# A change to a kernel

A Trainium2 kernel in raw Bass. Each change is traced through the code before it is run; then its result is given, and at the end why.

## The inputs

From the reference program:

~~~python
kernel_name = 'mk_perceiver_d1_seqx_r2_2ac3cc'
~~~

The reference program's inputs, by name, type and shape:

~~~text
x: float32 [8, 64, 512]
ctx_1024: float32 [8, 512, 512]
L0_xattn_Wq: float32 [512, 512]
L0_xattn_bq: float32 [512]
L0_xattn_Wk: float32 [512, 512]
L0_xattn_bk: float32 [512]
L0_xattn_Wv: float32 [512, 512]
L0_xattn_bv: float32 [512]
L0_xattn_Wo: float32 [512, 512]
L0_xattn_bo: float32 [512]
L0_attn_w_qkv: float32 [512, 1536]
L0_attn_proj_matrix: float32 [16, 32, 128]
L0_attn_w_out: float32 [512, 512]
L0_attn_b_out: float32 [512]
L0_ffn_gate_w: float32 [16, 512]
L0_ffn_Wg: float32 [16, 1024, 512]
L0_ffn_Wu: float32 [16, 1024, 512]
L0_ffn_Wd: float32 [16, 512, 1024]
L0_ffn_Ws_g: float32 [1024, 512]
L0_ffn_Ws_u: float32 [1024, 512]
L0_ffn_Ws_d: float32 [512, 1024]
~~~

## The kernel

This version passes the check below. Parts that the changes do not touch are left out, as marked.

~~~python
from contextlib import ExitStack
import numpy as np
import concourse.bass as bass
from concourse import mybir
F32 = mybir.dt.float32
F32R = mybir.dt.float32r
U32 = mybir.dt.uint32
ALU = mybir.AluOpType
ACT = mybir.ActivationFunctionType
AX = mybir.AxisListType
P = 128
B, L, S, D = 8, 64, 512, 512
H, HD, FEAT = 16, 32, 128
E, CAP, FF = 16, 8, 1024
TOK = B * L
NT = TOK // P
KT = D // P
NS = S // P
NF = FF // P
HPT = P // HD
PAIRS = H // 2
SLOTS = B * CAP
KVW = 48
LGW = 96
EPS = 1e-5
BANK = 512
def perceiver_block(nc, x_d, ctx_d, wq_d, bq_d, wk_d, bk_d, wv_d, bv_d, wo_d, bo_d, wqkv_d, proj_d,
                    wout_d, bout_d, gate_d, wg_d, wu_d, wd_d, wsg_d, wsu_d, wsd_d, out_d):
    main = ExitStack()
    with main:
        def sb(stack, name, shape, dt=F32):
            return stack.enter_context(nc.sbuf_tensor(name, shape, dt))
        def sem(name):
            return main.enter_context(nc.semaphore(name))
# ... lines 35 to 91 left out
        moe = ExitStack()
        ws_g = sb(moe, "ws_g", [P, KT, FF])
        ws_u = sb(moe, "ws_u", [P, KT, FF])
        w_u0 = sb(moe, "w_u0", [P, KT, FF])
        w_d0 = sb(moe, "w_d0", [P, NF, D])
        ws_d = sb(moe, "ws_d", [P, NF, D])
        x_slot = sb(moe, "x_slot", [P, KT, E, SLOTS])
        router = ExitStack()
        gate = sb(router, "gate", [P, KT, LGW])
        router.close()
        eo = sb(moe, "eo", [P, D])
        give = sb(moe, "give", [P, B, L])
        route = ExitStack()
        xn_moe = sb(route, "xn_moe", [P, NT, D])
        pick = sb(route, "pick", [P, E, SLOTS])
        spread_i = sb(route, "spread_i", [P, E, SLOTS])
        route.close()
        eo_slot = sb(moe, "eo_slot", [P, B, D])
        hid = sb(moe, "hid", [P, 2, BANK])
        top = ExitStack()
        top_w = sb(top, "top_w", [E, B, CAP])
        top_i = sb(top, "top_i", [E, B, CAP], U32)
        top_f = sb(top, "top_f", [E, B, CAP])
        top.close()
        give_last = sb(moe, "give_last", [P, NT, P])
        give_last_T = eo[:].rearrange("p (t h s) -> p t h s", t=NT, h=2)
        late = ExitStack()
        spread_w = sb(late, "spread_w", [P, E, SLOTS])
        late.close()
        hid_T = sb(moe, "hid_T", [P, 2, KT, P])
# ... lines 122 to 125 left out
        linv = sb(moe, "linv", [P, NT])
        w_g0 = sb(moe, "w_g0", [P, KT, FF])
        w_g1 = sb(moe, "w_g1", [P, KT, FF])
        w_u1 = sb(moe, "w_u1", [P, KT, FF])
        w_d1 = sb(moe, "w_d1", [P, NF, D])
        w_g, w_u, w_d = (w_g0, w_g1), (w_u0, w_u1), (w_d0, w_d1)
        score_T = give[:].rearrange("p b l -> p (b l)")[0:E]
        moe.close()
        ps = main.enter_context(nc.psum_tensor("ps", [P, 8, BANK], F32))
        def bank(n):
            return ps[:, n, :]
        x_in, wq_in, wv_in, bias_in = (sem(f"{n}_in") for n in ("x", "wq", "wv", "bias"))
        wk_in = [sem(f"wk_in{dt}") for dt in range(KT)]
        ctx0_in = [sem(f"ctx0_in{dt}") for dt in range(KT)]
        ctx_in, wqkv_in, wo_in, wout_in, rows_in = (sem(f"{n}_in") for n in ("ctx", "wqkv", "wo", "wout", "rows"))
        proj_in, gate_in = sem("proj_in"), sem("gate_in")
        wg_in, wu_in, wd_in = ([sem(f"{n}_in{i}") for i in range(2)] for n in ("wg", "wu", "wd"))
        wsg_in, wsu_in, wsd_in = sem("wsg_in"), sem("wsu_in"), sem("wsd_in")
        consts = sem("consts")
        chain = sem("dve_chain")
        stats_done, std_done, xn_done = sem("stats_done"), sem("std_done"), sem("xn_done")
        xnT_ps, xnT_act, xnT_dve = sem("xnT_ps"), sem("xnT_act"), sem("xnT_dve")
        w_hi, w_split = sem("w_hi"), sem("w_split")
        ctx_hi_done, ctx_split = sem("ctx_hi_done"), sem("ctx_split")
        k_ps, k_done, v_ps, v_done = sem("k_ps"), sem("k_done"), sem("v_ps"), sem("v_done")
        q_ps, q_done, diag_done = sem("q_ps"), sem("q_done"), sem("diag_done")
        score_ps, max_done, exp_done, inv_done, prob_done = (
            sem("score_ps"), sem("max_done"), sem("exp_done"), sem("inv_done"), sem("prob_done"))
        pT_ps = sem("pT_ps")
        pT_done = [sem("pT_done_act"), sem("pT_done_dve")]
        o_ps, o_done = sem("o_ps"), sem("o_done")
        xbias_done, res_ps, x_done = sem("xbias_done"), sem("res_ps"), sem("x_done")
        qkv_ps, qkv_act, qkv_dve = sem("qkv_ps"), sem("qkv_act"), sem("qkv_dve")
        vbd_zero = sem("vbd_zero")
        feat_ps, fexp_done, frelu_done, feat_done = (
            sem("feat_ps"), sem("fexp_done"), sem("frelu_done"), sem("feat_done"))
        kv_ps, kv_done, att_ps, att_done = sem("kv_ps"), sem("kv_done"), sem("att_ps"), sem("att_done")
        attT_ps, attT_act, attT_dve = sem("attT_ps"), sem("attT_act"), sem("attT_dve")
        logit_ps, lsub_done, lexp_done, score_done = (
            sem("logit_ps"), sem("lsub_done"), sem("lexp_done"), sem("score_done"))
        scoreT_ps, spread_done, pick_ps, pick_done = (
            sem("scoreT_ps"), sem("spread_done"), sem("pick_ps"), sem("pick_done"))
        slot_ps, slot_act, slot_dve = sem("slot_ps"), sem("slot_act"), sem("slot_dve")
        give_ps, give_done, last_T_done = sem("give_ps"), sem("give_done"), sem("last_T_done")
        last_done = [sem("last_done_act"), sem("last_done_dve")]
        g_ps, u_ps, gelu_done, hid_done = sem("g_ps"), sem("u_ps"), sem("gelu_done"), sem("hid_done")
        hidT_ps, hidT_done, down_ps, half_done, eo_done = (
            sem("hidT_ps"), sem("hidT_done"), sem("down_ps"), sem("half_done"), sem("eo_done"))
        eo_sent = [sem(f"eo_sent{i}") for i in range(2)]
        sx_done = sem("sx_done")
        y_ps, y_done, out_sent = sem("y_ps"), sem("y_done"), sem("out_sent")
        PROJ, TRANS, AV, SCORE = (0, 1), (2, 3), 4, (5, 6, 7)
        LN_BANK, RES_BANK = (2, 4, 0), (0, 4)
        LIN_ORDER = [("k", 0), ("k", 1), ("kv", 0), ("k", 2), ("kv", 1), ("k", 3), ("kv", 2),
                     ("q", 0), ("kv", 3), ("q", 1), ("q", 2), ("att", 0, (0, 1)), ("q", 3),
                     ("att", 0, (2, 3)), ("att", 1, (0, 1, 2, 3))]
        QKV_BY = [("act",), ("dve",)] * 2 + [("act", "dve")] * 4 + [("act",), ("dve",)] * 2
        HALF, QUARTER = FF // 2, FF // 4
        SHARED = [("s", 0, 0, HALF), ("s", 0, HALF, HALF)]
        SHARED += [("s", t, q * QUARTER, QUARTER) for t in range(1, NT) for q in range(4)]
        ITEMS, REST = SHARED[:2], SHARED[2:]
        for e in range(E):
            ITEMS.append(("e", e))
            if 1 <= e <= len(SHARED) - 2:
                ITEMS.append(REST.pop(0))
        AT = {item: n for n, item in enumerate(ITEMS)}
        LAST = len(ITEMS) - 1
        def eo_rows(e):
            halves = slice(0, SLOTS), slice(SLOTS, P)
            return halves[e % 2], halves[1 - e % 2]
        def width(n):
            return ITEMS[n][3] if ITEMS[n][0] == "s" else BANK
        def shared_before(n):
            return sum(item[0] == "s" for item in ITEMS[:n])
        def qkv_count(n, who):
            return sum(who in by for by in QKV_BY[:n + 1])
        block = main.enter_context(nc.Block())
        @block.sync
        def _(sp):
            for dt in range(KT):
                sp.dma_start(k_T[:, 0, dt], wk_d[:, dt]).then_inc(wk_in[dt], 16)
                sp.dma_start(ctx_raw[:, dt], ctx_d[0, :, dt]).then_inc(ctx0_in[dt], 16)
            for tile, src in ((bias_k, bk_d), (bias_q, bq_d), (bias_v, bv_d)):
                sp.dma_start(tile[:], src).then_inc(bias_in, 16)
            sp.dma_start(x[:], x_d.rearrange("(t p) d -> p t d", p=P)).then_inc(x_in, 16)
            sp.dma_start(o_T[:], wq_d).then_inc(wq_in, 16)
            sp.dma_start(k_T[:, 1], wv_d).then_inc(wv_in, 16)
            sp.dma_start(bo_rows[:], bo_d.partition_broadcast(P)).then_inc(rows_in, 16)
            with sp.Fori(1, B) as b:
                sp.wait_ge(ctx_split, b + KT - 1)
                sp.dma_start(ctx_raw[:], ctx_d[b]).then_inc(ctx_in, 16)
            sp.dma_start(w_o[:], wo_d).then_inc(wo_in, 16)
            sp.dma_start(w_qkv[:], wqkv_d).then_inc(wqkv_in, 16)
            sp.wait_ge(x_done, NT)
            sp.dma_start(bout_rows[:], bout_d.partition_broadcast(P)).then_inc(rows_in, 16)
            sp.wait_ge(vbd_zero, 2)
            for hh in range(HPT):
                rows = slice(HD * hh, HD * (hh + 1))
                sp.dma_start(proj[rows, :, hh, :], proj_d[:, rows, :].rearrange("t p f -> p t f")).then_inc(proj_in, 16)
            sp.dma_start(w_out[:], wout_d).then_inc(wout_in, 16)
            sp.wait_ge(qkv_ps, 12)
            sp.wait_ge(xbias_done, 2 * NT)
            sp.dma_start(gate[:], gate_d).then_inc(gate_in, 16)
            sp.dma_start(ws_g[:], wsg_d).then_inc(wsg_in, 16)
            sp.dma_start(ws_u[:], wsu_d).then_inc(wsu_in, 16)
            sp.wait_ge(kv_ps, NT * KT)
            sp.dma_start(w_u0[:], wu_d[0]).then_inc(wu_in[0], 16)
            sp.dma_start(w_d0[:], wd_d[0]).then_inc(wd_in[0], 16)
            sp.dma_start(ws_d[:], wsd_d).then_inc(wsd_in, 16)
            sp.wait_ge(att_done, 2 * NT)
            sp.dma_start(w_g0[:], wg_d[0]).then_inc(wg_in[0], 16)
            for e in range(1, E):
                buf = e % 2
                if e == 2:
                    sp.wait_ge(x_done, 2 * NT)
                if e >= 2:
                    sp.wait_ge(g_ps, AT["e", e - 2] + 1)
                sp.dma_start(w_g[buf][:], wg_d[e]).then_inc(wg_in[buf], 16)
                if e >= 2:
                    sp.wait_ge(u_ps, AT["e", e - 2] + 1)
                sp.dma_start(w_u[buf][:], wu_d[e]).then_inc(wu_in[buf], 16)
                if e >= 2:
                    sp.wait_ge(down_ps, AT["e", e - 2] + 1)
                sp.dma_start(w_d[buf][:], wd_d[e]).then_inc(wd_in[buf], 16)
            for t in range(NT):
                sp.wait_ge(y_done, t + 1)
                sp.dma_start(out_d[P * t:P * (t + 1), :], x[:, t, :]).then_inc(out_sent, 16)
            sp.wait_ge(out_sent, 16 * NT)
        @block.gpsimd
        def _(pool):
            pool.memset(ident[:], 0.0).then_inc(consts, 1)
            pool.memset(ones[:], 1.0).then_inc(consts, 1)
            pool.memset(q_diag[:], 0.0).then_inc(consts, 1)
            pool.iota(iota_p[:], [[0, 1]], base=0, channel_multiplier=1,
                      allow_small_or_imprecise_dtypes=True).then_inc(consts, 1)
            pool.wait_ge(consts, 4)
            pool.affine_select(out=ident[:], in_=ident[:], compare_op=ALU.not_equal, fill=1.0, base=0,
                               pattern=[[-1, P]], channel_multiplier=1).then_inc(consts, 1)
            def build_diag(b):
                for hh in range(HPT):
                    rows = slice(HD * hh, HD * (hh + 1))
                    cols = slice(L * (hh % 2), L * (hh % 2 + 1))
                    pool.tensor_copy(q_diag[rows, :, hh // 2, cols],
                                     q_T[rows, :, bass.ds(b * L, L)]).then_inc(diag_done, 1)
            def add_row_bias(i, row_bias):
                pool.wait_ge(xn_done, NT * (i + 1))
                for t in range(NT):
                    pool.tensor_tensor(x[:, t, :], x[:, t, :], row_bias[:], ALU.add).then_inc(xbias_done, 1)
            pool.wait_ge(q_done, KT)
            build_diag(0)
            pool.wait_ge(rows_in, 16)
            pool.wait_ge(diag_done, HPT)
            add_row_bias(0, bo_rows)
            pool.wait_ge(xbias_done, NT)
            with pool.Fori(1, B) as b:
                pool.wait_ge(score_ps, b * PAIRS)
                build_diag(b)
            pool.wait_ge(x_done, NT)
            pool.memset(proj[:], 0.0).then_inc(vbd_zero, 1)
            pool.memset(v_bd[:], 0.0).then_inc(vbd_zero, 1)
            pool.wait_ge(vbd_zero, 2)
            for par in range(2):
                rows = slice(L * par, L * (par + 1))
                pool.memset(v_bd[rows, :, :, par, HD:HD + 1], 1.0).then_inc(vbd_zero, 1)
            pool.wait_ge(vbd_zero, 4)
            pool.wait_ge(rows_in, 32)
            add_row_bias(1, bout_rows)
            pool.wait_ge(x_done, 2 * NT)
            pool.memset(spread_i[:], 0.0).then_inc(consts, 1)
            pool.memset(spread_w[:], 0.0).then_inc(consts, 1)
            pool.wait_ge(logit_ps, 1)
            pool.memset(eo[:], 0.0).then_inc(consts, 1)
            for e in range(E - 1):
                pool.wait_ge(eo_done, e + 1)
                for b in range(B):
                    pool.dma_start(eo_slot[CAP * e:CAP * (e + 1), b, :],
                                   eo[SLOTS * (e % 2) + CAP * b:SLOTS * (e % 2) + CAP * (b + 1), :]).then_inc(eo_sent[e % 2], 16)
        @block.scalar
        def _(act):
            def ln_std(k, tiles=range(NT)):
                for t in tiles:
                    act.wait_ge(stats_done, NT * k + t + 1)
                    act.activation(std[:, t:t + 1], var_eps[:, t:t + 1], ACT.Sqrt).then_inc(std_done, 1)
            def ln_copy(k):
                for dt in (0, 2):
                    act.wait_ge(xnT_ps, KT * k + dt + 1)
                    act.copy(xn_T[:, dt, :], bank(LN_BANK[k] + dt)).then_inc(xnT_act, 1)
            def ctx_high(b, par):
                act.wait_ge(ctx_in, b * 16)
                act.copy(ctx_hi[:, par], ctx_raw[:]).then_inc(ctx_hi_done, 1)
            def first_high():
                for dt in range(KT):
                    act.wait_ge(wk_in[dt], 16)
                    act.copy(wk_hi[:, dt], k_T[:, 0, dt]).then_inc(w_hi, 1)
                    act.wait_ge(ctx0_in[dt], 16)
                    act.copy(ctx_hi[:, 0, dt], ctx_raw[:, dt]).then_inc(ctx_hi_done, 1)
            def v_out(b, par, st):
                act.wait_ge(v_ps, b * NS + st + 1)
                act.copy(v_s[:, par, st, :], bank(PROJ[st % 2])).then_inc(v_done, 1)
            def first_k_out(ht):
                act.wait_ge(k_ps, ht + 1)
                act.activation(k_T[:, 0, ht, :], bank(PROJ[ht % 2]), ACT.Identity, bias=bias_k[:, ht:ht + 1],
                               scale=1.0).then_inc(k_done, 1)
            def probs_T_out(b):
                for ht in range(KT):
                    act.wait_ge(pT_ps, b * PAIRS + 2 * ht + 1)
                    act.copy(probs_T[:, ht % 2, 0].rearrange("p s c -> p (s c)"), bank(TRANS[0])).then_inc(pT_done[0], 1)
            def values_and_exponents(b, par):
                for p in range(PAIRS):
                    if p % 2 == 0:
                        v_out(b, par, p // 2)
                    act.wait_ge(max_done, b * PAIRS + p + 1)
                    act.activation(probs[:, p, :], bank(SCORE[p % 3]), ACT.Exp, bias=neg_max[:, p:p + 1], scale=1.0,
                                   accum_out=row_sum[:, p:p + 1]).then_inc(exp_done, 1)
            first_high()
            act.wait_ge(bias_in, 48)
            act.wait_ge(w_split, KT)
            first_k_out(0)
            ln_std(0, (0, 1))
# ... lines 345 to 353 left out
            def step(b, par, more=True):
                if more:
                    ctx_high(b + 1, 1 - par)
                probs_T_out(b - 1)
                values_and_exponents(b, par)
# ... lines 359 to 363 left out
            ln_std(1)
            ln_copy(1)
            for n in range(12):
                if "act" not in QKV_BY[n]:
                    continue
                act.wait_ge(qkv_ps, n + 1)
                if n < 4:
                    act.copy(kl_T[:, n, :], bank(n % 4)).then_inc(qkv_act, 1)
                elif n < 8:
                    act.wait_ge(vbd_zero, 4)
                    act.copy(v_bd[0:L, n - 4, :, 0, 0:HD],
                             ps[0:L, n % 4, :].rearrange("p (h c) -> p h c", c=HD)).then_inc(qkv_act, 1)
                else:
                    act.copy(ql_T[:, n - 8, :], bank(n % 4)).then_inc(qkv_act, 1)
            u = w = 0
            for kind, i, *tiles in LIN_ORDER:
                if kind in "kq":
                    for _ in range(4):
                        act.wait_ge(feat_ps, u + 1)
                        if u >= 4:
                            act.wait_ge(feat_done, u - 3)
                        act.activation(exps[:, u % 4, :], bank(u % 3), ACT.Exp).then_inc(fexp_done, 1)
                        if u % 2 == 0:
                            act.activation(relus[:, u // 2 % 2, :], bank(u % 3), ACT.Relu).then_inc(frelu_done, 1)
                        u += 1
                elif kind == "kv":
                    for t in range(NT):
                        act.wait_ge(kv_ps, w + 1)
                        act.copy(kv[:, t, HPT * i:HPT * (i + 1), :],
                                 ps[:, 3 + w % 2, 0:HPT * 2 * KVW].rearrange("p (h c) -> p h c", h=HPT)).then_inc(kv_done, 1)
                        w += 1
            for dt in (0, 2):
                act.wait_ge(attT_ps, dt + 1)
                act.copy(att_T[:, dt, :], bank(dt)).then_inc(attT_act, 1)
            ln_std(2)
            ln_copy(2)
            act.wait_ge(lsub_done, 1)
            act.activation(logit[:], logit[:], ACT.Exp).then_inc(lexp_done, 1)
            def item_gelu(n):
                act.wait_ge(g_ps, n + 1)
                w = width(n)
                act.activation(hid[:, n % 2, 0:w], ps[:, 2 * (n % 2), 0:w], ACT.Gelu).then_inc(gelu_done, 1)
            def item_out(n):
                act.wait_ge(hidT_ps, n + 1)
                w = width(n)
                act.copy(hid_T[:, n % 2].rearrange("p j c -> p (j c)")[:, 0:w], ps[:, 4 + n % 2, 0:w]).then_inc(hidT_done, 1)
                if n == LAST:
                    act.wait_ge(down_ps, n + 1)
                    act.copy(hid[0:64, n % 2, :], ps[0:64, 6 + n % 2, :]).then_inc(last_done[0], 1)
                elif ITEMS[n][0] == "e":
                    e = ITEMS[n][1]
                    act.wait_ge(down_ps, n + 1)
                    if e >= 2:
                        act.wait_ge(eo_sent[e % 2], 16 * B * (e // 2))
                    mine, other = eo_rows(e)
                    act.copy(eo[mine, :], ps[other, 6 + n % 2, :]).then_inc(half_done, 1)
            item_gelu(0)
            item_gelu(1)
            for g in range(0, 2 * KT, 2):
                act.wait_ge(slot_ps, g + 1)
                act.copy(x_slot[:, g // 2, :, 0:32].rearrange("p e (t s) -> p t e s", t=2),
                         bank(5).rearrange("p (t e s) -> p t e s", t=2, e=E)).then_inc(slot_act, 1)
            item_out(0)
            for n in range(2, len(ITEMS)):
                item_gelu(n)
                item_out(n - 1)
            item_out(len(ITEMS) - 1)
        @block.vector
        def _(dve):
            links = [0]
            def link(ins):
                links[0] += 1
                ins.then_inc(chain, 1)
                dve.wait_ge(chain, links[0])
            def ln_stats(t):
                link(dve.bn_stats(stats[:, t, :], x[:, t, :]))
                link(dve.bn_aggr(mean_var[:, t, :], stats[:, t, :]))
                dve.tensor_scalar(var_eps[:, t:t + 1], mean_var[:, t, 1:2], EPS, None, ALU.add).then_inc(stats_done, 1)
            def ln_rows(k, t, xn):
                r, v, w = rstd[:, t:t + 1], var_eps[:, t:t + 1], newton[:, t:t + 1]
                dve.wait_ge(std_done, NT * k + t + 1)
                link(dve.reciprocal(r, std[:, t:t + 1]))
                link(dve.scalar_tensor_tensor(out=w, in0=r, scalar=r, in1=v, op0=ALU.mult, op1=ALU.mult))
                link(dve.tensor_scalar(w, w, -0.5, 1.5, ALU.mult, ALU.add))
                link(dve.tensor_tensor(r, r, w, ALU.mult))
                dve.tensor_scalar(xn[:, t, :], x[:, t, :], mean_var[:, t, 0:1], r,
                                  ALU.subtract, ALU.mult).then_inc(xn_done, 1)
            def residual_ln(k, xn):
                for t in range(NT):
                    if k:
                        dve.wait_ge(xbias_done, NT * (k - 1) + t + 1)
                        dve.wait_ge(res_ps, NT * (k - 1) + t + 1)
                        dve.tensor_tensor(x[:, t, :], bank(RES_BANK[k - 1] + t), x[:, t, :], ALU.add).then_inc(x_done, 1)
                        dve.wait_ge(x_done, NT * (k - 1) + t + 1)
                    ln_stats(t)
                    if t:
                        ln_rows(k, t - 1, xn)
                ln_rows(k, NT - 1, xn)
            def ln_copy(k):
                for dt in (1, 3):
                    dve.wait_ge(xnT_ps, KT * k + dt + 1)
                    dve.tensor_copy(xn_T[:, dt, :], bank(LN_BANK[k] + dt)).then_inc(xnT_dve, 1)
            def ctx_low(b, par):
                dve.wait_ge(ctx_hi_done, b + KT)
                dve.tensor_tensor(ctx_lo[:, par], ctx_raw[:], ctx_hi[:, par].bitcast(F32),
                                  ALU.subtract).then_inc(ctx_split, 1)
            def w_low(n, lo, raw, hi):
                dve.wait_ge(w_hi, n)
                dve.tensor_tensor(lo, raw, hi.bitcast(F32), ALU.subtract).then_inc(w_split, 1)
            def first_low():
                for dt in range(KT):
                    w_low(dt + 1, wk_lo[:, dt], k_T[:, 0, dt], wk_hi[:, dt])
                    dve.wait_ge(ctx_hi_done, dt + 1)
                    dve.tensor_tensor(ctx_lo[:, 0, dt], ctx_raw[:, dt], ctx_hi[:, 0, dt].bitcast(F32),
                                      ALU.subtract).then_inc(ctx_split, 1)
            def k_out(b, par):
                for ht in range(KT):
                    dve.wait_ge(k_ps, b * KT + ht + 1)
                    dve.tensor_scalar(k_T[:, par, ht, :], bank(PROJ[ht % 2]), bias_k[:, ht:ht + 1], None,
                                      ALU.add).then_inc(k_done, 1)
            def probs_T_out(b):
                for ht in range(KT):
                    dve.wait_ge(pT_ps, b * PAIRS + 2 * ht + 2)
                    dve.tensor_copy(probs_T[:, ht % 2, 1].rearrange("p s c -> p (s c)"), bank(TRANS[1])).then_inc(pT_done[1], 1)
            def o_out(b):
                dve.wait_ge(o_ps, b * KT + KT)
                for hh in range(HPT):
                    rows = slice(HD * hh, HD * (hh + 1))
                    cols = slice(L * (hh % 2), L * (hh % 2 + 1))
                    dve.tensor_tensor(o_T[rows, :, bass.ds(b * L, L)],
                                      bank(AV).rearrange("p (t c) -> p t c", t=KT)[rows, :, cols],
                                      bias_v[rows, :].unsqueeze(2).to_broadcast([HD, KT, L]), ALU.add).then_inc(o_done, 1)
            def normalise(b, p):
                dve.wait_ge(exp_done, b * PAIRS + p + 1)
                dve.reciprocal(row_inv[:, p:p + 1], row_sum[:, p:p + 1]).then_inc(inv_done, 1)
                dve.wait_ge(inv_done, b * PAIRS + p + 1)
                dve.tensor_scalar(probs[:, p, :], probs[:, p, :], row_inv[:, p:p + 1], None,
                                  ALU.mult).then_inc(prob_done, 1)
            def softmax(b):
                for p in range(PAIRS):
                    dve.wait_ge(score_ps, b * PAIRS + p + 1)
                    dve.tensor_reduce(neg_max[:, p:p + 1], bank(SCORE[p % 3]), AX.X, ALU.max,
                                      negate=True).then_inc(max_done, 1)
                    if p:
                        normalise(b, p - 1)
                normalise(b, PAIRS - 1)
# ... lines 510 to 521 left out
            def step(b, par, more=True):
                k_out(b, par)
                probs_T_out(b - 1)
                o_out(b - 1)
                if more:
                    ctx_low(b + 1, 1 - par)
                softmax(b)
# ... lines 529 to 536 left out
            for n in range(12):
# ... lines 538 to 540 left out
                if n < 4:
                    dve.tensor_copy(kl_T[:, n, :], bank(n % 4)).then_inc(qkv_dve, 1)
                elif n < 8:
                    dve.wait_ge(vbd_zero, 4)
                    dve.tensor_copy(v_bd[L:P, n - 4, :, 1, 0:HD],
                                    ps[L:P, n % 4, :].rearrange("p (h c) -> p h c", c=HD)).then_inc(qkv_dve, 1)
                else:
                    dve.tensor_copy(ql_T[:, n - 8, :], bank(n % 4)).then_inc(qkv_dve, 1)
            u = a = 0
            for kind, i, *tiles in LIN_ORDER:
                if kind in "kq":
                    for r in range(4):
                        dve.wait_ge(fexp_done, u + 1)
                        dst = k_feat[:, i % 2, r, :] if kind == "k" else q_feat[:, 4 * i + r, :]
                        if kind == "k" and i >= 2:
                            dve.wait_ge(kv_ps, NT * (i - 1))
                        if u % 2 == 0:
                            dve.wait_ge(frelu_done, u // 2 + 1)
                            dve.scalar_tensor_tensor(out=dst, in0=exps[:, u % 4, :], scalar=1.0,
                                                     in1=relus[:, u // 2 % 2, :], op0=ALU.min,
                                                     op1=ALU.add).then_inc(feat_done, 1)
                        else:
                            link(dve.tensor_scalar(exps[:, u % 4, :], exps[:, u % 4, :], 1.0, None, ALU.min))
                            dve.scalar_tensor_tensor(out=dst, in0=bank(u % 3), scalar=0.0, in1=exps[:, u % 4, :],
                                                     op0=ALU.max, op1=ALU.add).then_inc(feat_done, 1)
                        u += 1
                elif kind == "att":
                    for t in tiles[0]:
                        dve.wait_ge(att_ps, a + 1)
# ... lines 570 to 581 left out
            def over_experts(v):
                return v[:].unsqueeze(2).to_broadcast([P, NT, E])
            def item_hidden(n):
                dve.wait_ge(gelu_done, n + 1)
                dve.wait_ge(u_ps, n + 1)
                w = width(n)
                dve.tensor_tensor(hid[:, n % 2, 0:w], hid[:, n % 2, 0:w], ps[:, 2 * (n % 2) + 1, 0:w],
                                  ALU.mult).then_inc(hid_done, 1)
            def item_sum(n):
                kind, i = ITEMS[n][:2]
                if kind == "s":
                    if shared_before(n):
                        dve.wait_ge(sx_done, shared_before(n))
                    dve.wait_ge(down_ps, n + 1)
                    dve.tensor_tensor(x[:, i, :], bank(6 + n % 2), x[:, i, :], ALU.add).then_inc(sx_done, 1)
                elif n == LAST:
                    dve.wait_ge(down_ps, n + 1)
                    dve.tensor_copy(hid[64:P, n % 2, :], ps[64:P, 6 + n % 2, :]).then_inc(last_done[1], 1)
                else:
                    dve.wait_ge(half_done, i + 1)
                    mine, _ = eo_rows(i)
                    dve.tensor_tensor(eo[mine, :], ps[mine, 6 + n % 2, :], eo[mine, :], ALU.add).then_inc(eo_done, 1)
            dve.wait_ge(logit_ps, 1)
            got = ps[:, 6, 0:NT * LGW].rearrange("p (t c) -> p t c", t=NT)[:, :, 0:E]
# ... lines 606 to 619 left out
            link(dve.tensor_copy(top_f[:], top_i[:]))
            odd = top_f[:].rearrange("e (t u) c -> e t u c", u=2)[:, :, 1, :]
            link(dve.tensor_scalar(odd, odd, float(L), None, ALU.add))
            dve.wait_ge(consts, 7)
            own = ident[0:E, 0:E].unsqueeze(2).to_broadcast([E, E, SLOTS])
            for src, dst in ((top_f, spread_i), (top_w, spread_w)):
                flat = src[:].rearrange("e b c -> e (b c)").unsqueeze(1).to_broadcast([E, E, SLOTS])
                dve.tensor_tensor(dst[0:E], flat, own, ALU.mult).then_inc(spread_done, 1)
            item_hidden(0)
            pick2 = pick[:].rearrange("p e s -> p (e s)")
            for i in range(2):
                dve.wait_ge(pick_ps, i + 1)
                cols = slice(BANK * i, BANK * (i + 1))
                dve.tensor_scalar(pick2[:, cols], bank(4 + i), iota_p[:, 0:1], None, ALU.is_equal).then_inc(pick_done, 1)
            dve.wait_ge(pick_done, 2)
            for i in range(2):
                dve.wait_ge(pick_ps, i + 3)
                half_e = slice(E // 2 * i, E // 2 * (i + 1))
                dve.tensor_tensor(pick_w[:, :, half_e, :].rearrange("p b e c -> p e b c"),
                                  pick[:, half_e, :].rearrange("p e (b c) -> p e b c", b=B),
                                  bank(6 + i).rearrange("p (e b c) -> p e b c", e=E // 2, b=B), ALU.mult).then_inc(pick_done, 1)
            dve.wait_ge(pick_done, 4)
            dve.wait_ge(consts, 8)
            for t in range(NT):
                slots = slice(2 * CAP * t, 2 * CAP * (t + 1))
                src = pick_w[:, 2 * t:2 * t + 2, E - 1, :].unsqueeze(1).to_broadcast([P, 2, 2, CAP])
                dve.tensor_copy(give_last_T[:, t, :, slots].rearrange("p h (b c) -> p h b c", c=CAP), src).then_inc(last_T_done, 1)
            item_hidden(1)
            for g in range(1, 2 * KT, 2):
                dve.wait_ge(slot_ps, g + 1)
                dve.tensor_copy(x_slot[:, g // 2, :, 32:64].rearrange("p e (t s) -> p t e s", t=2),
                                bank(7).rearrange("p (t e s) -> p t e s", t=2, e=E)).then_inc(slot_dve, 1)
            item_sum(0)
            for i in range(2):
                dve.wait_ge(give_ps, i + 1)
                for par in range(2):
                    src = bank(5 + 2 * i).rearrange("p (b u l) -> p b u l", u=2, l=L).rearrange(
                        "p (t v) u l -> p t v u l", v=2)[:, :, par, par, :]
                    dst = give[:, 4 * i:4 * (i + 1), :].rearrange("p (t v) l -> p t v l", v=2)[:, :, par, :]
                    dve.tensor_copy(dst, src).then_inc(give_done, 1)
            dve.wait_ge(give_ps, 3)
            dve.tensor_copy(give_last[:].rearrange("p t c -> p (t c)"), bank(4)).then_inc(give_done, 1)
            for n in range(2, len(ITEMS)):
                item_hidden(n)
                item_sum(n - 1)
            item_sum(len(ITEMS) - 1)
            dve.wait_ge(sx_done, len(SHARED))
            for t in range(NT):
                dve.wait_ge(y_ps, t + 1)
                dve.tensor_tensor(x[:, t, :], bank(t), x[:, t, :], ALU.add).then_inc(y_done, 1)
        @block.tensor
        def _(pe):
            def ln_transpose(k, xn):
                for t in range(NT):
                    pe.wait_ge(xn_done, NT * k + t + 1)
                    for dt in range(KT):
                        ins = pe.transpose(ps[:, LN_BANK[k] + dt, P * t:P * (t + 1)], xn[:, t, P * dt:P * (dt + 1)],
                                           ident[:])
                        if t == NT - 1:
                            ins.then_inc(xnT_ps, 1)
            def xn_T_ready(k):
                pe.wait_ge(xnT_act, 2 * (k + 1))
                pe.wait_ge(xnT_dve, 2 * (k + 1))
            def product3(dst, lhs, rhs):
                (l_hi, l_lo), (r_hi, r_lo) = lhs, rhs
                for dt in range(KT):
                    for i, (a, c) in enumerate(((l_hi, r_hi), (l_hi, r_lo), (l_lo, r_hi))):
                        ins = pe.matmul(dst, a(dt), c(dt), start=(dt == 0 and i == 0), stop=(dt == KT - 1 and i == 2))
                return ins
            def project_k(b, par, first=False):
                pe.wait_ge(ctx_split, b + KT)
                for ht in range(KT):
                    if ht >= 2:
                        pe.wait_ge(k_done, b * KT + ht - 1)
                    elif not first:
                        pe.wait_ge(v_done, b * NS + ht - 1)
                    cols = slice(P * ht, P * (ht + 1))
                    product3(bank(PROJ[ht % 2]),
                             (lambda dt: wk_hi[:, dt, cols], lambda dt: wk_lo[:, dt, cols]),
                             (lambda dt: ctx_hi[:, par, dt, :], lambda dt: ctx_lo[:, par, dt, :])).then_inc(k_ps, 1)
            def project_v(b, par, st):
                if st >= 2:
                    pe.wait_ge(v_done, b * NS + st - 1)
                else:
                    pe.wait_ge(k_done, b * KT + st + 3)
                cols = slice(P * st, P * (st + 1))
                product3(bank(PROJ[st % 2]),
                         (lambda dt: ctx_hi[:, par, dt, cols], lambda dt: ctx_lo[:, par, dt, cols]),
                         (lambda dt: wv_hi[:, dt, :], lambda dt: wv_lo[:, dt, :])).then_inc(v_ps, 1)
            def values_and_scores(b, par, first=False):
                for p in range(PAIRS):
                    if p % 2 == 0:
                        project_v(b, par, p // 2)
                        pe.wait_ge(k_done, b * KT + p // 2 + 1)
                    if p == 0:
                        pe.wait_ge(diag_done, b * HPT + HPT)
                    if not (first and p < 3):
                        pe.wait_ge(exp_done, b * PAIRS + (p - 2 if p >= 3 else (-1, 0, -2)[p]))
                    pe.matmul(bank(SCORE[p % 3]), q_diag[:, p // 2, p % 2, :], k_T[:, par, p // 2, :],
                              start=True, stop=True).then_inc(score_ps, 1)
            def probs_transpose(b, ht):
                for pr in range(2):
                    pe.wait_ge(prob_done, b * PAIRS + 2 * ht + pr + 1)
                    if ht:
                        pe.wait_ge(pT_done[pr], b * KT + ht)
                    for st in range(NS):
                        ins = pe.transpose(ps[:, TRANS[pr], P * st:P * (st + 1)],
                                           probs[:, 2 * ht + pr, P * st:P * (st + 1)], ident[:])
                    ins.then_inc(pT_ps, 1)
            def attend(b, par, ht):
                for pr in range(2):
                    pe.wait_ge(pT_done[pr], b * KT + ht + 1)
                for st in range(NS):
                    for pr in range(2):
                        cols = slice(2 * HD * (2 * ht + pr), 2 * HD * (2 * ht + pr + 1))
                        ins = pe.matmul(ps[64 * pr:64 * (pr + 1), AV, P * ht:P * (ht + 1)], v_s[:, par, st, cols],
                                        probs_T[:, ht % 2, pr, st, :], start=(st == 0), stop=(st == NS - 1),
                                        skip_group_check=True)
                ins.then_inc(o_ps, 1)
            def attention(b, par):
                pe.wait_ge(v_done, b * NS + NS)
                probs_transpose(b, 0)
                for ht in range(1, KT):
                    probs_transpose(b, ht)
                    attend(b, par, ht - 1)
                attend(b, par, KT - 1)
# ... lines 746 to 758 left out
            def step(b, par):
                project_k(b, par)
                attention(b - 1, 1 - par)
                values_and_scores(b, par)
# ... lines 763 to 767 left out
            def residual(k, rows_T, w):
                for t in range(NT):
                    for dt in range(KT):
                        ins = pe.matmul(bank(RES_BANK[k] + t), rows_T[:, dt, P * t:P * (t + 1)], w[:, dt, :],
                                        start=(dt == 0), stop=(dt == KT - 1))
                    ins.then_inc(res_ps, 1)
# ... lines 774 to 779 left out
            def qkv_out(n):
                if "act" in QKV_BY[n]:
                    pe.wait_ge(qkv_act, qkv_count(n, "act"))
                if "dve" in QKV_BY[n]:
                    pe.wait_ge(qkv_dve, qkv_count(n, "dve"))
            for n in range(12):
                if n >= 4:
                    qkv_out(n - 4)
                for dt in range(KT):
                    if 4 <= n < 8:
                        t = n - 4
                        a, c = xn_T[:, dt, P * t:P * (t + 1)], w_qkv[:, dt, 2 * D:3 * D]
                    else:
                        at = D + P * n if n < 4 else P * (n - 8)
                        a, c = w_qkv[:, dt, at:at + P], xn_T[:, dt, :]
                    ins = pe.matmul(bank(n % 4), a, c, start=(dt == 0), stop=(dt == KT - 1))
# ... lines 796 to 800 left out
            for kind, i, *tiles in LIN_ORDER:
                if kind in "kq":
                    for r in range(4):
                        if u >= 3:
                            pe.wait_ge(feat_done, u - 2)
                        if kind == "k":
                            lhs, rhs = kl_T[:, i, P * r:P * (r + 1)], proj[:, i].rearrange("p h f -> p (h f)")
                        else:
                            lhs, rhs = proj[:, i, r, :], ql_T[:, i, :]
                        pe.matmul(bank(u % 3), lhs, rhs, start=True, stop=True).then_inc(feat_ps, 1)
                        u += 1
                elif kind == "kv":
                    for t in range(NT):
                        pe.wait_ge(feat_done, (4 * i + t if i < 4 else 0) + 1)
                        if w >= 2:
                            pe.wait_ge(kv_done, w - 1)
# ... lines 817 to 821 left out
                        w += 1
                else:
                    pe.wait_ge(kv_done, 8 * (i + 1))
                    pe.wait_ge(feat_done, 16 + 8 * (i + 1))
# ... lines 826 to 850 left out
            def item_up(n, weights, shared, off, in_, shared_in, done):
                dst = 2 * (n % 2) + off
                if ITEMS[n][0] == "e":
                    e = ITEMS[n][1]
                    pe.wait_ge(in_[e % 2], 16 * (e // 2 + 1))
                    for dt in range(KT):
                        for fh in range(2):
                            ins = pe.matmul(ps[64 * fh:64 * (fh + 1), dst, :], x_slot[:, dt, e, :],
                                            weights[e % 2][:, dt, BANK * fh:BANK * (fh + 1)],
                                            start=(dt == 0), stop=(dt == KT - 1), skip_group_check=True)
                else:
                    _, t, f, w = ITEMS[n]
                    pe.wait_ge(shared_in, 16)
                    for dt in range(KT):
                        ins = pe.matmul(ps[:, dst, 0:w], xn_T[:, dt, P * t:P * (t + 1)], shared[:, dt, f:f + w],
                                        start=(dt == 0), stop=(dt == KT - 1))
                ins.then_inc(done, 1)
            def item_gate(n):
                item_up(n, w_g, ws_g, 0, wg_in, wsg_in, g_ps)
            def item_value(n):
                item_up(n, w_u, ws_u, 1, wu_in, wsu_in, u_ps)
            def item_transpose(n):
                pe.wait_ge(hid_done, n + 1)
                for j in range(width(n) // P):
                    ins = pe.transpose(ps[:, 4 + n % 2, P * j:P * (j + 1)], hid[:, n % 2, P * j:P * (j + 1)], ident[:])
                ins.then_inc(hidT_ps, 1)
            def item_down(n):
                pe.wait_ge(hidT_done, n + 1)
                if ITEMS[n][0] == "e":
                    e = ITEMS[n][1]
                    pe.wait_ge(wd_in[e % 2], 16 * (e // 2 + 1))
                    for j in range(KT):
                        for fh in range(2):
                            ins = pe.matmul(ps[64 * fh:64 * (fh + 1), 6 + n % 2, :],
                                            hid_T[:, n % 2, j, 64 * fh:64 * (fh + 1)], w_d[e % 2][:, KT * fh + j, :],
                                            start=(j == 0), stop=(j == KT - 1), skip_group_check=True)
                else:
                    tiles = width(n) // P
                    pe.wait_ge(wsd_in, 16)
                    for j in range(tiles):
                        ins = pe.matmul(bank(6 + n % 2), hid_T[:, n % 2, j, :], ws_d[:, ITEMS[n][2] // P + j, :],
                                        start=(j == 0), stop=(j == tiles - 1))
                ins.then_inc(down_ps, 1)
            pe.wait_ge(gate_in, 16)
            for t in range(NT):
                for dt in range(KT):
                    ins = pe.matmul(ps[:, 6, LGW * t:LGW * (t + 1)], xn_T[:, dt, P * t:P * (t + 1)], gate[:, dt, :],
                                    start=(dt == 0), stop=(dt == KT - 1))
            ins.then_inc(logit_ps, 1)
            item_gate(0)
            pe.wait_ge(score_done, 1)
            for t in range(NT):
                ins = pe.transpose(ps[0:E, 7, P * t:P * (t + 1)], logit[:, t, :], ident[:])
            ins.then_inc(scoreT_ps, 1)
            item_value(0)
            item_gate(1)
            for k, (src, first) in enumerate(((spread_i, 4), (spread_w, 6))):
                pe.wait_ge(spread_done, k + 1)
                for i in range(2):
                    pe.matmul(bank(first + i), ones[:], src[:].rearrange("p e s -> p (e s)")[:, BANK * i:BANK * (i + 1)],
                              start=True, stop=True).then_inc(pick_ps, 1)
            item_value(1)
            pe.wait_ge(pick_done, 4)
            for g in range(2 * KT):
                if g >= 2:
                    pe.wait_ge(slot_dve if g % 2 else slot_act, g // 2)
                for i in range(2):
                    t = 2 * (g % 2) + i
                    ins = pe.matmul(ps[:, 5 + 2 * (g % 2), 256 * i:256 * (i + 1)], xn_moe[:, t, P * (g // 2):P * (g // 2 + 1)],
                                    pick[:, :, 2 * CAP * t:2 * CAP * (t + 1)], start=True, stop=True)
                ins.then_inc(slot_ps, 1)
            item_transpose(0)
            pe.wait_ge(slot_act, KT)
            pe.wait_ge(slot_dve, KT)
            item_gate(2)
            item_down(0)
            for b in range(B):
                ins = pe.transpose(ps[:, 5 + 2 * (b // 4), P * (b % 4):P * (b % 4 + 1)],
                                   pick_w[:, b].rearrange("p e c -> p (e c)"), ident[:])
                if b % 4 == 3:
                    ins.then_inc(give_ps, 1)
            pe.wait_ge(last_T_done, NT)
            for t in range(NT):
                ins = pe.transpose(ps[:, 4, P * t:P * (t + 1)], give_last_T[:, t].rearrange("p h s -> p (h s)"), ident[:])
            ins.then_inc(give_ps, 1)
            for n in range(2, len(ITEMS)):
                if n > 2:
                    item_gate(n)
                else:
                    pe.wait_ge(give_done, 5)
                item_transpose(n - 1)
                item_value(n)
                item_down(n - 1)
            item_transpose(len(ITEMS) - 1)
            item_down(len(ITEMS) - 1)
            for par in range(2):
                pe.wait_ge(eo_sent[par], 16 * B * ((E - par) // 2))
            sent = CAP * (E - 1)
            for b in range(B):
                rows = slice(L * (b % 2), L * (b % 2 + 1))
                pe.matmul(ps[rows, b // 2, :], give[0:sent, b, :], eo_slot[0:sent, b, :], start=True, stop=False,
                          skip_group_check=True)
            for part in range(2):
                pe.wait_ge(last_done[part], 1)
            for t in range(NT):
                pe.matmul(bank(t), give_last[:, t, :], hid[:, LAST % 2, :], start=False, stop=True,
                          skip_group_check=True).then_inc(y_ps, 1)
def rows_first(w, tiles):
    return np.ascontiguousarray(w.reshape(*w.shape[:-2], tiles, P, w.shape[-1]).swapaxes(-3, -2))
def kernel(**inputs):
    import concourse.bacc as bacc
    from concourse.bass_utils import run_bass_kernel_spmd
    a = {k: np.asarray(v) for k, v in inputs.items()}
    gate = np.zeros((D, LGW), np.float32)
    gate[:, :E] = a["L0_ffn_gate_w"].T
    arrays = {
        "x": np.ascontiguousarray(a["x"].reshape(TOK, D)),
        "ctx": rows_first(a["ctx_1024"].swapaxes(1, 2), KT),
        "wq": rows_first(a["L0_xattn_Wq"], KT),
        "bq": np.ascontiguousarray(a["L0_xattn_bq"].reshape(KT, P).T),
        "wk": rows_first(a["L0_xattn_Wk"], KT),
        "bk": np.ascontiguousarray(a["L0_xattn_bk"].reshape(KT, P).T),
        "wv": rows_first(a["L0_xattn_Wv"], KT),
        "bv": np.ascontiguousarray(a["L0_xattn_bv"].reshape(KT, P).T),
        "wo": rows_first(a["L0_xattn_Wo"], KT),
        "bo": a["L0_xattn_bo"],
        "wqkv": rows_first(a["L0_attn_w_qkv"], KT),
        "proj": np.ascontiguousarray(a["L0_attn_proj_matrix"].reshape(KT, HPT * HD, FEAT)),
        "wout": rows_first(a["L0_attn_w_out"], KT),
        "bout": a["L0_attn_b_out"],
        "gate": rows_first(gate, KT),
        "wg": rows_first(a["L0_ffn_Wg"].swapaxes(1, 2), KT),
        "wu": rows_first(a["L0_ffn_Wu"].swapaxes(1, 2), KT),
        "wd": rows_first(a["L0_ffn_Wd"].swapaxes(1, 2), NF),
        "wsg": rows_first(a["L0_ffn_Ws_g"].T, KT),
        "wsu": rows_first(a["L0_ffn_Ws_u"].T, KT),
        "wsd": rows_first(a["L0_ffn_Ws_d"].T, NF),
    }
    nc = bacc.Bacc("TRN2", target_bir_lowering=False, num_devices=1)
    args = [nc.dram_tensor(f"in_{k}", v.shape, mybir.dt.from_np(v.dtype), kind="ExternalInput").ap() for k, v in arrays.items()]
    out = nc.dram_tensor("out", (TOK, D), F32, kind="ExternalOutput").ap()
    perceiver_block(nc, *args, out)
    r = run_bass_kernel_spmd(nc, [{f"in_{k}": v for k, v in arrays.items()}], core_ids=[0])
    return r.results[0]["out"].reshape(B, L, D)
~~~

## The check

Each version is built for the chip and then run in the instruction-level simulator with its race detector on. The run must end, and the outputs must be finite and agree with the reference within bounds. A version can fail by a data race, a semaphore race, a deadlock, NaN or inf, wrong values, a read of memory that it has not written, or a refusal by the build. The simulator fills memory that was never written with NaN and refuses most reads of bytes that still belong to an earlier tile.

## Change 1, to the kernel above

~~~diff
--- before.py
+++ after.py
@@ -180,13 +180,12 @@
                      ("q", 0), ("kv", 3), ("q", 1), ("q", 2), ("att", 0, (0, 1)), ("q", 3),
                      ("att", 0, (2, 3)), ("att", 1, (0, 1, 2, 3))]
         QKV_BY = [("act",), ("dve",)] * 2 + [("act", "dve")] * 4 + [("act",), ("dve",)] * 2
-        HALF, QUARTER = FF // 2, FF // 4
-        SHARED = [("s", 0, 0, HALF), ("s", 0, HALF, HALF)]
-        SHARED += [("s", t, q * QUARTER, QUARTER) for t in range(1, NT) for q in range(4)]
+        QUARTER = FF // 4
+        SHARED = [("s", t, q * QUARTER, QUARTER) for t in range(NT) for q in range(4)]
         ITEMS, REST = SHARED[:2], SHARED[2:]
         for e in range(E):
             ITEMS.append(("e", e))
-            if 1 <= e <= len(SHARED) - 2:
+            if REST and e:
                 ITEMS.append(REST.pop(0))
         AT = {item: n for n, item in enumerate(ITEMS)}
         LAST = len(ITEMS) - 1
@@ -295,11 +294,6 @@
             pool.memset(spread_w[:], 0.0).then_inc(consts, 1)
             pool.wait_ge(logit_ps, 1)
             pool.memset(eo[:], 0.0).then_inc(consts, 1)
-            for e in range(E - 1):
-                pool.wait_ge(eo_done, e + 1)
-                for b in range(B):
-                    pool.dma_start(eo_slot[CAP * e:CAP * (e + 1), b, :],
-                                   eo[SLOTS * (e % 2) + CAP * b:SLOTS * (e % 2) + CAP * (b + 1), :]).then_inc(eo_sent[e % 2], 16)
         @block.scalar
         def _(act):
             def ln_std(k, tiles=range(NT)):
@@ -403,10 +397,20 @@
                 act.wait_ge(g_ps, n + 1)
                 w = width(n)
                 act.activation(hid[:, n % 2, 0:w], ps[:, 2 * (n % 2), 0:w], ACT.Gelu).then_inc(gelu_done, 1)
+            def send(n):
+                if ITEMS[n][0] == "s":
+                    return
+                e = ITEMS[n][1]
+                act.wait_ge(eo_done, e + 1)
+                for b in range(B):
+                    act.dma_start(eo_slot[CAP * e:CAP * (e + 1), b, :],
+                                  eo[SLOTS * (e % 2) + CAP * b:SLOTS * (e % 2) + CAP * (b + 1), :]).then_inc(eo_sent[e % 2], 16)
             def item_out(n):
                 act.wait_ge(hidT_ps, n + 1)
                 w = width(n)
                 act.copy(hid_T[:, n % 2].rearrange("p j c -> p (j c)")[:, 0:w], ps[:, 4 + n % 2, 0:w]).then_inc(hidT_done, 1)
+                if 0 < n < LAST:
+                    send(n - 1)
                 if n == LAST:
                     act.wait_ge(down_ps, n + 1)
                     act.copy(hid[0:64, n % 2, :], ps[0:64, 6 + n % 2, :]).then_inc(last_done[0], 1)
@@ -424,10 +428,13 @@
                 act.copy(x_slot[:, g // 2, :, 0:32].rearrange("p e (t s) -> p t e s", t=2),
                          bank(5).rearrange("p (t e s) -> p t e s", t=2, e=E)).then_inc(slot_act, 1)
             item_out(0)
-            for n in range(2, len(ITEMS)):
+            for n in range(2, LAST):
                 item_gelu(n)
                 item_out(n - 1)
-            item_out(len(ITEMS) - 1)
+            item_out(LAST - 1)
+            send(LAST - 1)
+            item_gelu(LAST)
+            item_out(LAST)
         @block.vector
         def _(dve):
             links = [0]
@@ -659,10 +666,12 @@
                     dve.tensor_copy(dst, src).then_inc(give_done, 1)
             dve.wait_ge(give_ps, 3)
             dve.tensor_copy(give_last[:].rearrange("p t c -> p (t c)"), bank(4)).then_inc(give_done, 1)
-            for n in range(2, len(ITEMS)):
+            for n in range(2, LAST):
                 item_hidden(n)
                 item_sum(n - 1)
-            item_sum(len(ITEMS) - 1)
+            item_sum(LAST - 1)
+            item_hidden(LAST)
+            item_sum(LAST)
             dve.wait_ge(sx_done, len(SHARED))
             for t in range(NT):
                 dve.wait_ge(y_ps, t + 1)
@@ -933,16 +942,19 @@
             for t in range(NT):
                 ins = pe.transpose(ps[:, 4, P * t:P * (t + 1)], give_last_T[:, t].rearrange("p h s -> p (h s)"), ident[:])
             ins.then_inc(give_ps, 1)
-            for n in range(2, len(ITEMS)):
+            pe.wait_ge(give_done, 5)
+            for n in range(2, LAST):
                 if n > 2:
                     item_gate(n)
-                else:
-                    pe.wait_ge(give_done, 5)
                 item_transpose(n - 1)
                 item_value(n)
                 item_down(n - 1)
-            item_transpose(len(ITEMS) - 1)
-            item_down(len(ITEMS) - 1)
+            item_transpose(LAST - 1)
+            item_down(LAST - 1)
+            item_gate(LAST)
+            item_value(LAST)
+            item_transpose(LAST)
+            item_down(LAST)
             for par in range(2):
                 pe.wait_ge(eo_sent[par], 16 * B * ((E - par) // 2))
             sent = CAP * (E - 1)
~~~

### Trace

1. Hunks in order.
 - Item table: `SHARED` becomes 16 quarter items `("s", t, q*256, 256)`. `ITEMS`, `AT` and `LAST` change, and so do the widths of items 0 and 1.
 - Pool: the loop that sent `eo` to `eo_slot` (waits `eo_done`, increments `eo_sent`) is removed.
 - Scalar: `send(n)` issues those DMAs, called inside `item_out` and once after the loop. The loop stops at `LAST - 1`; `item_gelu(LAST)` and `item_out(LAST)` come last.
 - Vector: the loop stops at `LAST - 1`, then `item_sum(LAST - 1)`, `item_hidden(LAST)`, `item_sum(LAST)`.
 - Tensor: `give_done >= 5` moves ahead of the loop. The tail becomes transpose and down of `LAST - 1`, then gate, value, transpose and down of `LAST`.

2. Item table by hand. `SHARED[:2]` gives n=0 (f=0) and n=1 (f=256), both t=0. Then n=2 is e0, n=3 is e1, n=4 is s(0,512), n=5 is e2, n=6 is s(0,768). For k≥1, e_k sits at n=2k+1. `REST` holds 14 entries, popped at e=1..14, so at e=15 it is empty. The total is 2+16+14=32, so `LAST`=31 is e15, and n=30 is s(3,768). All 16 shared items appear, matching `sx_done >= len(SHARED)` = 16. `shared_before(30)` = 15, also reachable.

3. Do the narrower items 0 and 1 leave something unwritten? Gate and value write `ps[:, dst, 0:256]`; gelu, multiply and transpose use `width(n)`=256. `hid_T` gets columns 0:256, and `item_down` runs tiles=2 with `ws_d` rows `f//128 + j`: 0,1 for n=0, 2,3 for n=1, and 6,7 for f=768, within NF=8. Each down starts with `start=(j == 0)` on a full 512-column bank, and `item_sum` reads that bank. Every byte read is written.

4. Sends: are all fifteen issued? `item_out(n)` calls `send(n - 1)` for 0<n<31. `item_out(3)` sends e0, `item_out(4)` sends e1, `item_out(6)` sends e2, `item_out(30)` sends e14 (n=29). The extra `send(LAST - 1)` is n=30, a shared item, and returns. Even experts 0..14 make 8 batches, odd 1..13 make 7. The tensor waits are 16*8*8=1024 and 16*8*(15//2)=896, which are exactly the totals.

5. Is reuse of `eo` protected? Before copying e≥2 the scalar engine waits `eo_sent[e % 2] >= 128*(e // 2)`. For e2 (n=5) that is 128 on semaphore 0; e0 was issued in `item_out(3)`. For e3 (n=7) it is 128 on semaphore 1; e1 was issued in `item_out(4)`. For e14 (n=29), 896 on semaphore 0 covers e0..e12. The batch for e itself is issued only later on this engine, so no later batch can fill the count. Eight DMAs share the semaphore, and the Trainium skill's DMA page warns that an intermediate value of a shared semaphore says little; here each wait asks for the full total of everything issued, so only complete landing meets it.

6. Who writes the `eo` bytes before a send reads? The scalar copy raises `half_done`, the vector add waits for it and raises `eo_done`, and `send` waits `eo_done >= e + 1`. The DMA therefore reads finished rows, and the wait stands on the issuing sequencer. Operands are F32 SBUF to F32 SBUF, 8 partitions, step one row in dim 0, issued from ACT; no cast, so the hardware path is legal.

7. The pool loop supplied program order behind the `spread_i` memset, and `eo_slot` takes the space of `xn_moe`, `pick` and `spread_i`. Is the new DMA ordered behind them? The vector engine waits `consts >= 7` and later 8 before its uses, and its pick reads precede `item_sum(2)`. The slot matmuls reading `xn_moe` and `pick` precede down(2) on the tensor queue, whose matmuls complete in program order. `eo_done` 1 follows down_ps 3 through `half_done`. The scalar wait on `eo_done` inherits all of this. The `give_last_T` alias of `eo` is read by transposes before down(2), so the first copy into `eo` is also behind them.

8. Does the scalar wait inside `item_out` create a cycle? Middle trip, `item_out(4)`: gelu(5) ran first, hidT_ps 5 arrives, the copy raises hidT_done 5, then `send(3)` waits eo_done 2. The vector engine reaches sum(3) after hidden(4), which needs gelu(4) (already issued) and u_ps 5 from value(4), before transpose(4). sum(3) needs half_done 2 from `item_out(3)`. Nothing waits on scalar work still ahead. `hidT_done` precedes the send, so the tensor engine is not held by it.

9. Tail trace. Tensor loop trip n=30: gate(30), transpose(29), value(30), down(29). Scalar: gelu(30), out(29). Vector: hidden(30), sum(29). Transpose(30) needs hid_done 31, given by hidden(30). out(30) raises hidT_done 31, and down(30) raises down_ps 31 for sum(30). `send(29)` waits eo_done 15 from sum(29). Next gate(31) raises g_ps 32, gelu(31) follows, value(31), hidden(31), transpose(31), out(31), down(31). `wg_in[1]` must reach 16*8=128 for e15; sync loads it after `g_ps >= AT["e", 13] + 1` = 28. The chain ends.

10. Banks in the tail. Item 31 uses banks 2, 3, 5, 7, last used by 29. Banks 2 and 3 were consumed by hid_done 30, waited by transpose(29). Bank 5 was consumed by hidT_done 30, waited by down(29). Bank 7 is read by the e14 half copy and sum(29); out(31), whose hidT_done gates down(31), sits after the eo_done 15 wait. `hid[:, 1]` is rewritten by gelu(31) after g_ps 32, which follows transpose(29). In the loop, `hid_T[:, n % 2]` is rewritten only after transpose(n), behind down(n-2). The final copies split bank 7 as partitions 0:64 and 64:128, different quadrants.

11. The final give matmuls start in banks 0..3. Item 30 used 0 and 1, item 31 used 2 and 3, and transpose(31) waited hid_done 32. `LAST % 2` is 1 both where `hid` is filled and where it is read. The moved `give_done >= 5` wait still precedes transpose(1) into bank 5. Gate(2) runs before it, as earlier.

12. Weight buffers: every expert refill is keyed by `AT`, so e-2 resolves to the new positions. `ws_g`, `ws_u` and `ws_d` have their own space in `moe` beside the expert buffers, and shared items running until n=30 overwrite none. Lines 122 to 125 and 826 to 850 are left out; nothing printed suggests that they depend on the old item count.

13. Weighing. The riskiest new access is the scalar-issued DMA from `eo` into `eo_slot`. It is closed by `act.wait_ge(eo_done, e + 1)` before it, and by the `eo_sent` wait before `eo` is rewritten. Semaphore totals, the serialised tail and the bank reuse all close, so the version is expected to pass.

Verdict before the run: it passes the check (chance of passing: 93 in 100).

### Result

The version passed the check.

## Why change 1 passed

A near version deadlocked:

~~~text
DeadlockException: Deadlock detected!
simulate(): machine quiescent with 7 timeline(s) still parked — deadlock:
  Core 0: PE waits for ACT, ACT waits for PE.
  The program has branches, so an instruction said to be still to come may never run.
  Core 0: PE is stuck at I-4388 (EventSemaphore, just before kernel.py:884): hidT_done (Sem196) is 28 and must be >= 29. ACT I-1028 (TensorCopy, kernel.py:409) would add 1, but comes 1 instruction after I-1026, where ACT is stuck; 1 more instruction would add to it.
[cut]
~~~

From that version to this one (the hunks that bear on the fault; 4 others are left out):

~~~diff
--- before.py
+++ after.py
@@ -425,8 +429,11 @@
                          bank(5).rearrange("p (t e s) -> p t e s", t=2, e=E)).then_inc(slot_act, 1)
             item_out(0)
-            for n in range(2, len(ITEMS)):
+            for n in range(2, LAST):
                 item_gelu(n)
                 item_out(n - 1)
-            item_out(len(ITEMS) - 1)
+            item_out(LAST - 1)
+            send(LAST - 1)
+            item_gelu(LAST)
+            item_out(LAST)
         @block.vector
         def _(dve):
@@ -934,18 +943,17 @@
                 ins = pe.transpose(ps[:, 4, P * t:P * (t + 1)], give_last_T[:, t].rearrange("p h s -> p (h s)"), ident[:])
             ins.then_inc(give_ps, 1)
-            for n in range(2, len(ITEMS)):
-                if n == 2:
-                    pe.wait_ge(give_done, 5)
-                elif n < LAST:
+            pe.wait_ge(give_done, 5)
+            for n in range(2, LAST):
+                if n > 2:
                     item_gate(n)
                 item_transpose(n - 1)
-                if n == LAST:
-                    item_down(n - 1)
-                    item_gate(n)
                 item_value(n)
-                if n < LAST:
-                    item_down(n - 1)
-            item_transpose(len(ITEMS) - 1)
-            item_down(len(ITEMS) - 1)
+                item_down(n - 1)
+            item_transpose(LAST - 1)
+            item_down(LAST - 1)
+            item_gate(LAST)
+            item_value(LAST)
+            item_transpose(LAST)
+            item_down(LAST)
             for par in range(2):
                 pe.wait_ge(eo_sent[par], 16 * B * ((E - par) // 2))
~~~

The easiest place to break is the tail, where `item_gate(LAST)` now comes after `item_down(LAST - 1)`. That down waits for `hidT_done`, which the scalar engine raises in `item_out(LAST - 1)`. The version holds because the scalar engine makes the same turn: `item_out(LAST - 1)` stands before `item_gelu(LAST)`.

The near version turned only the tensor side. At `if n == LAST:` it ran `item_down(n - 1)` and then `item_gate(n)`, while the scalar loop still ran `item_gelu(n)` before `item_out(n - 1)`. With its 14 shared items and 16 experts, `LAST` is 29. Down 28 waits for `hidT_done` 29, and the message gives 28 with PE stuck at I-4388. The missing increment is ACT I-1028, behind I-1026, likely the `act.wait_ge(g_ps, n + 1)` of `item_gelu(29)`, which needs 30. The gate that would give it stands behind PE's blocked wait. The rule comes from the code and the message: a wait blocks everything behind it on its queue.

In the kernel before the change, `item_gate(n)` preceded `item_down(n - 1)`, so the scalar order was safe. Now `LAST` is 31: out 30 raises `hidT_done` 31, down 30 runs, gate 31 raises `g_ps` 32, and gelu 31 follows.

The trace in hindsight. Step 9 decided the outcome: it put "out(30) raises hidT_done 31" before gate 31 and "gelu(31) follows", the order whose lack parked the near version. Step 8 closed the added `eo_done` wait by placing the `hidT_done` copy before `send`. Step 13 named the DMA from `eo` as the riskiest access; the near run shows that the tail order was at least as delicate. Step 12 left open lines 122 to 125 and 826 to 850; the pass settles for the simulator that nothing there breaks the new item count. A chip run of this order is not run.

To carry over. When one engine's last trip of a software pipeline is reordered, follow each wait in that trip to its increment on the other engine and check that the other engine does not first wait for something the reorder moved later.
